# Graph attention layer with residual addition and layer normalisation

A Trainium2 kernel in raw Bass, and a series of changes to it. Each change is traced through the code, then its result is given.

The kernel computes masked graph attention over 4096 nodes of width 64, so `NB` is 32, `C` is 8, `T` is 4 and `U` is 8, and it adds `x` and normalises each row. A prologue splits `x` into fp16 parts, computes the scores and builds the weighted operand `g`. In each chunk the sync engine loads adjacency units into `ring`, the scalar engine cleans them, the vector engine codes them in `code`, the tensor engine transposes and multiplies them into `acc`, and the pool finishes and stores chunks 0 to 6 while the vector engine finishes chunk 7. Each handover is counted on a semaphore such as `clean_ready`, `code_ready`, `transposed`, `turned_ready`, `products_done`, `sums_taken` or `total_ready`. When `flag` is 1, every engine but the pool also runs a `general` block that recomputes all rows.

## The inputs

The reference program's inputs, by name, type and shape:

~~~text
x: float32 [4096, 64]
adj: int32 [4096, 4096]
L0_gnn_a: float32 [128, 1]
~~~

## The kernel

This version passes the check below.

~~~python
from contextlib import ExitStack
import concourse.bass as bass
from concourse import mybir
import numpy as np
ALU = mybir.AluOpType
ACT = mybir.ActivationFunctionType
AX_X = mybir.AxisListType.X
F32 = mybir.dt.float32
F16 = mybir.dt.float16
BF16 = mybir.dt.bfloat16
FP8 = mybir.dt.float8e4
I32 = mybir.dt.int32
RMAX = bass.bass_isa.ReduceOp.max
P = 128
SLOPE = 0.01
NEG_INF = -9000000000000000.0
EPS = 1e-5
ABOVE = 1.0
ABOVE_BYTE = 1.875
BELOW = float(np.array([0x00B80000], np.uint32).view(np.float32)[0])
BELOW_BYTE = -1.0
G_SCALE = 2048.0
MAX_SPREAD = 9.0
MIN_X, MAX_X = 0.5, 16.0
MAX_TOP = 60.0
def gat_layernorm(nc, x, adj, a, out):
    N, D = x.shape
    NB = N // P
    T = 4
    C = NB // T
    H = 2
    UW = N // H
    UB = UW // P
    U = T * H
    W = D + 1
    BANK = 512
    Q = 4
    HALF = NB // 2
    G = NB // 2
    x_b = x.rearrange("(g p q) d -> p g q d", p=P, q=2)
    out_b = out.rearrange("(g p q) d -> p g q d", p=P, q=2)
    adj_b = adj.rearrange("(g p q) j -> g q p j", p=P, q=2)
    a_row = a.rearrange("(a n) o -> o a n", a=2)
    a_col = a.rearrange("(a n) o -> n (a o)", a=2)
    with ExitStack() as ctx:
        def sb(name, shape, dt):
            return ctx.enter_context(nc.sbuf_tensor(name, shape, dt))
        def pb(name, shape, dt):
            return ctx.enter_context(nc.psum_tensor(name, shape, dt))
        def sem(name):
            return ctx.enter_context(nc.semaphore(name))
        CLEANS, CODES, TURNED = 4, 2, 2
        THRS = 2
        ring = sb("ring", [P, U, UW], I32)
        clean = sb("clean", [P, CLEANS, UW], BF16)
        thr = sb("thr", [P, THRS, N], BF16)
        code = sb("code", [P, CODES, UW], BF16)
        turned = sb("turned", [P, TURNED, UW], BF16)
        ident = sb("ident", [P, P], F32)
        ident16 = sb("ident16", [P, P], BF16)
        ident16h = sb("ident16h", [P, P], F16)
        ones = sb("ones", [P, P], F32)
        eps = sb("eps", [P, T], F32)
        inv_d = sb("inv_d", [P, T], F32)
        neg_half = sb("neg_half", [P, T], F32)
        xs = sb("xs", [P, NB, D], F32)
        d_all = sb("d_all", [P, N], F32)
        g = sb("g", [P, 2, NB, 2, W], F16)
        ns = sb("ns", [P, NB], F32)
        ratio = sb("ratio", [P, NB, 2], F32)
        mean_row = sb("mean_row", [P, D], F32)
        flag = sb("flag", [P, 1], I32)
        x16 = sb("x16", [P, NB, 2, D], F16)
        xt16 = sb("xt16", [P, N], F16)
        g32 = sb("g32", [P, 2, NB, W], F32)
        tree = sb("tree", [P, NB // 2, D], F32)
        a_rows = sb("a_rows", [P, 2, D], F32)
        a_cols = sb("a_cols", [P, 2], F32)
        a16 = sb("a16", [P, 2, 2], F16)
        a_rep = sb("a_rep", [P, 2, P], F16)
        sd = sb("sd", [P, 2, NB], F32)
        stats = sb("stats", [P, 4], F32)
        top = sb("top", [P, 4], F32)
        bias = sb("bias", [P, 2], F32)
        spread = sb("spread", [P, 6], F32)
        e12 = sb("e12", [P, 2, NB], F32)
        u = sb("u", [P, NB], F32)
        f = sb("f", [P, NB], F32)
        both = sb("both", [P, T, 2, 2 * W], F32)
        total = sb("total", [P, T, W], F32)
        empty = sb("empty", [P, T], F32)
        den = sb("den", [P, T], F32)
        rden = sb("rden", [P, T], F32)
        fill = sb("fill", [P, T, D], F32)
        full = sb("full", [P, T, D], F32)
        att = sb("att", [P, T, D], F32)
        z = sb("z", [P, T, D], F32)
        zsum = sb("zsum", [P, T], F32)
        mean = sb("mean", [P, T], F32)
        zc = sb("zc", [P, T, D], F32)
        sq = sb("sq", [P, T, D], F32)
        vsum = sb("vsum", [P, T], F32)
        vmean = sb("vmean", [P, T], F32)
        var = sb("var", [P, T], F32)
        rstd = sb("rstd", [P, T], F32)
        res = sb("res", [P, T, D], F32)
        spare = x16.rearrange("p b h d -> p (b h d)").bitcast(F32)
        last_total = spare[:, 0:T * W].rearrange("p (t w) -> p t w", t=T)
        last_full, last_z, last_res = (spare[:, T * (W + k * D):T * (W + (k + 1) * D)].rearrange("p (t d) -> p t d", t=T)
                                       for k in range(3))
        last_empty = sb("last_empty", [P, T], F32)
        last_den = sb("last_den", [P, T], F32)
        last_rden = sb("last_rden", [P, T], F32)
        last_stats = sb("last_stats", [P, T, 6], F32)
        last_mean_var = sb("last_mean_var", [P, T, 2], F32)
        last_var = sb("last_var", [P, T], F32)
        last_rstd = sb("last_rstd", [P, T], F32)
        gadj, ge, gt = (ring[:, k * H:(k + 1) * H, :].rearrange("p h w -> p (h w)") for k in range(3))
        ge, gt = ge.bitcast(F32), gt.bitcast(F32)
        gv = sb("gv", [P, 10], F32)
        gxt = gt[0:D, 0:BANK]
        gen_rep = gt[0:D, BANK:BANK + P]
        gx = att[:, 0, :]
        gy = sq
        pt = pb("pt", [P, 2, 2 * UW // 2], BF16)
        acc = pb("acc", [P, T, BANK], F32)
        def words(ap):
            return ap.bitcast(F32)
        def rows_of(ap, b):
            return ap[:, (b // 2) * 2 * P:(b // 2 + 1) * 2 * P].rearrange("p (i q) -> p q i", q=2)[:, b % 2, :]
        def early_bank(k):
            return acc[:, k, :] if k < T else pt[:, (k - T) // 2, :].bitcast(F32)[:, (k % 2) * BANK:(k % 2 + 1) * BANK]
        x_loaded = [sem(f"x_loaded{q}") for q in range(Q)]
        a_loaded = sem("a_loaded")
        zeroed = sem("zeroed")
        x_high = sem("x_high")
        x_low = [sem(f"x_low{q}") for q in range(Q)]
        a16_step = sem("a16_step")
        a_rep_ready = sem("a_rep_ready")
        x_transposed = sem("x_transposed")
        xt_copied = sem("xt_copied")
        sd_summed = sem("sd_summed")
        sd_ready = sem("sd_ready")
        ns_ready = sem("ns_ready")
        consts_ready = sem("consts_ready")
        d_summed = sem("d_summed")
        d_copied = sem("d_copied")
        stats_ready = sem("stats_ready")
        top_ready = sem("top_ready")
        bias_ready = sem("bias_ready")
        e_ready = sem("e_ready")
        e_scaled = sem("e_scaled")
        g32_ready = [sem(f"g32_ready{half}") for half in range(2)]
        g32_by_pool = sem("g32_by_pool")
        ghi_ready = [sem(f"ghi_ready{half}") for half in range(2)]
        glo_ready = [sem(f"glo_ready{half}") for half in range(2)]
        flag_step = sem("flag_step")
        flag_ready = sem("flag_ready")
        u_ready = sem("u_ready")
        f_ready = sem("f_ready")
        ratio_ready = sem("ratio_ready")
        tree_step = sem("tree_step")
        tree_ready = sem("tree_ready")
        mean_summed = sem("mean_summed")
        mean_ready = sem("mean_ready")
        unit_loaded = [sem(f"unit_loaded{m}") for m in range(U)]
        clean_ready = sem("clean_ready")
        thr_ready = sem("thr_ready")
        code_ready = sem("code_ready")
        transposed = sem("transposed")
        turned_ready = sem("turned_ready")
        products_done = sem("products_done")
        sums_taken = sem("sums_taken")
        total_ready = sem("total_ready")
        den_step = sem("den_step")
        rden_ready = sem("rden_ready")
        rows_step = sem("rows_step")
        z_ready = sem("z_ready")
        zsum_ready = sem("zsum_ready")
        sq_ready = sem("sq_ready")
        vsum_ready = sem("vsum_ready")
        rstd_ready = sem("rstd_ready")
        res_ready = sem("res_ready")
        res_stored = sem("res_stored")
        last_step = sem("last_step")
        last_var_ready = sem("last_var_ready")
        last_rstd_ready = sem("last_rstd_ready")
        last_res_ready = sem("last_res_ready")
        last_stored = sem("last_stored")
        gen_ready = sem("gen_ready")
        gen_xt = sem("gen_xt")
        gen_d = sem("gen_d")
        gen_loaded = sem("gen_loaded")
        gen_step = sem("gen_step")
        gen_masked = sem("gen_masked")
        gen_weights = sem("gen_weights")
        gen_turned = sem("gen_turned")
        gen_copied = sem("gen_copied")
        gen_summed = sem("gen_summed")
        gen_var = sem("gen_var")
        gen_dev = sem("gen_dev")
        gen_res = sem("gen_res")
        gen_stored = sem("gen_stored")
        block = ctx.enter_context(nc.Block())
        def general(eng):
            eng.wait_ge(flag_ready, 1)
            return eng.If(eng.value_load(flag[0:1, 0:1], min_val=0, max_val=1) > 0)
        def unit(c, m):
            return (c, m) if m < U else (c + 1, m - U)
        def at(c, m, back=0):
            n = c * U + (m + 1 - back)
            return None if isinstance(n, int) and n < 1 else n
        def pairs(ap):
            return ap.rearrange("p (g q) d -> p g q d", q=2)
        def tile_rows(c, t):
            return adj_b[c * (T // 2) + t // 2, t % 2]
        def tile(c, t):
            n = c * T + t
            return slice(n, n + 1) if isinstance(n, int) else bass.ds(n, 1)
        @block.sync
        def _(sp):
            bq = NB // Q
            for q in range(Q):
                sp.dma_start(pairs(xs)[:, q * bq // 2:(q + 1) * bq // 2], x_b[:, q * bq // 2:(q + 1) * bq // 2])\
                    .then_inc(x_loaded[q], 16)
            def load(c, m):
                sp.dma_start(ring[:, m, :], tile_rows(c, m // H)[:, (m % H) * UW:(m % H + 1) * UW])\
                    .then_inc(unit_loaded[m], 16)
            for m in range(U):
                load(0, m)
            with sp.Fori(1, C) as c:
                for m in range(U):
                    sp.wait_ge(clean_ready, c * U + (m + 1 - U))
                    load(c, m)
            for t in range(T):
                sp.wait_ge(last_res_ready, t + 1)
                sp.dma_start(out_b[:, (C - 1) * (T // 2) + t // 2, t % 2, :], last_res[:, t, :])\
                    .then_inc(last_stored, 16)
            sp.wait_ge(last_stored, T * 16)
            with general(sp):
                def load_tile(k):
                    sp.dma_start(gadj, adj.rearrange("(k p) j -> k p j", p=P)[k]).then_inc(gen_loaded, 16)
                    sp.dma_start(gx, x.rearrange("(k p) d -> k p d", p=P)[k]).then_inc(gen_loaded, 16)
                def store_tile(k):
                    sp.wait_ge(gen_res, k + 1)
                    sp.dma_start(out.rearrange("(k p) d -> k p d", p=P)[k], gy[:, 3, :]).then_inc(gen_stored, 16)
                    sp.wait_ge(gen_stored, (k + 1) * 16)
                load_tile(0)
                with sp.Fori(0, NB - 1) as k:
                    store_tile(k)
                    load_tile(k + 1)
                store_tile(NB - 1)
        @block.tensor
        def _(pe):
            def products_wait(c, m):
                pe.wait_ge(turned_ready, at(c, m))
                if m % H == 0:
                    pe.wait_ge(sums_taken, c * T + (m // H + 1))
            def transposes(c, m, then=None):
                c, m = unit(c, m)
                pe.wait_ge(code_ready, at(c, m))
                if at(c, m, 2) is not None:
                    pe.wait_ge(turned_ready, at(c, m, 2))
                for b in range(UB):
                    if then and b == UB - 1:
                        products_wait(*unit(*then))
                    last = nc.tensor.transpose(pt[:, m % 2, b * P:(b + 1) * P],
                                               rows_of(code[:, m % CODES, :], b), ident16[:, :])
                last.then_inc(transposed, 1)
            def products(c, m):
                t = m // H
                for b in range(UB):
                    blk = (m % H) * UB + b
                    planes = turned[:, m % TURNED, b * P:(b + 1) * P].bitcast(FP8).rearrange("p (i h) -> p h i", h=2)
                    nc.tensor.matmul(acc[:, t, 0:2 * W], planes[:, 1, :],
                                     g[:, 0, blk, :, :].rearrange("p h w -> p (h w)"),
                                     start=(blk == 0), stop=(blk == NB - 1), skip_group_check=True)
                    last = nc.tensor.matmul(acc[:, t, 2 * W:4 * W], planes[:, 0, :],
                                            g[:, 1, blk, :, :].rearrange("p h w -> p (h w)"),
                                            start=False, stop=(blk == NB - 1), skip_group_check=True)
                last.then_inc(products_done, 1)
            pe.wait_ge(consts_ready, 8)
            for q in range(Q):
                pe.wait_ge(x_high, q + 1)
                pe.wait_ge(x_low[q], 1)
                for b in range(NB // Q):
                    last = nc.tensor.transpose(early_bank(q).bitcast(F16)[:, b * P:(b + 1) * P],
                                               x16[:, q * (NB // Q) + b, :, :].rearrange("p h d -> p (h d)"),
                                               ident16h[:, :])
                last.then_inc(x_transposed, 1)
            pe.wait_ge(a_rep_ready, 2)
            for q in range(Q):
                pe.wait_ge(xt_copied, q + 1)
                for b in range(q * NB // Q, (q + 1) * NB // Q):
                    last = nc.tensor.matmul(early_bank(7)[:, 4 * b:4 * b + 4], xt16[:, b * P:(b + 1) * P],
                                            a16[:, :, :].rearrange("p h a -> p (h a)"), start=True, stop=True)
            last.then_inc(sd_summed, 1)
            in_order = xt16.rearrange("p (g q i) -> p g i q", q=2, i=P)
            for k in range(N // BANK):
                if k >= 3:
                    pe.wait_ge(d_copied, k - 2)
                for h in range(2):
                    last = nc.tensor.matmul(early_bank(T + k % 3), a_rep[:, h, :], in_order[:, 2 * k:2 * k + 2],
                                            start=(h == 0), stop=(h == 1))
                last.then_inc(d_summed, 1)
            pe.wait_ge(tree_ready, 1)
            nc.tensor.matmul(early_bank(T - 1)[:, 0:D], ones[:, :], tree[:, 0, :], start=True, stop=True)\
                .then_inc(mean_summed, 1)
            pe.wait_ge(d_copied, N // BANK)
            pe.wait_ge(sd_ready, 1)
            pe.wait_ge(mean_ready, 1)
            transposes(0, 0)
            transposes(0, 1)
            for m in range(H):
                pe.wait_ge(glo_ready[m], 2)
                products_wait(0, m)
                products(0, m)
            transposes(0, 2)
            transposes(0, 3, (0, 2))
            for m in range(2, U):
                products(0, m)
                transposes(0, m + 2, (0, m + 1))
            with pe.Fori(1, C - 1) as c:
                for m in range(U):
                    products(c, m)
                    transposes(c, m + 2, (c, m + 1))
            for m in range(U):
                products(C - 1, m)
                if m + 2 < U:
                    transposes(C - 1, m + 2, (C - 1, m + 1))
                elif m + 1 < U:
                    products_wait(C - 1, m + 1)
            with general(pe):
                pe.wait_ge(gen_ready, 1)
                for k in range(N // BANK):
                    if k >= 1:
                        pe.wait_ge(gen_d, 2 * k)
                    for b in range(4):
                        last = nc.tensor.transpose(rows_of(early_bank(T)[0:D, :], b), xs[:, 4 * k + b, :],
                                                   ident[:, :])
                    last.then_inc(gen_xt, 1)
                    pe.wait_ge(gen_d, 2 * k + 1)
                    nc.tensor.matmul(early_bank(T + 2), gen_rep[:, :], gxt[:, :], start=True, stop=True)\
                        .then_inc(gen_xt, 1)
                pe.wait_ge(gen_d, 2 * (N // BANK))
                with pe.Fori(0, NB) as k:
                    pe.wait_ge(gen_weights, k + 1)
                    for h in range(4):
                        if h >= 1:
                            pe.wait_ge(gen_copied, k * 4 + h)
                        for b in range(8):
                            last = nc.tensor.transpose(early_bank(T + b // 4)[:, (b % 4) * P:(b % 4 + 1) * P],
                                                       rows_of(ge, h * 8 + b), ident[:, :])
                        last.then_inc(gen_turned, 1)
                    pe.wait_ge(gen_copied, k * 4 + 4)
                    for b in range(NB):
                        last = nc.tensor.matmul(acc[:, 0, 0:D], gt[:, b * P:(b + 1) * P], xs[:, b, :],
                                                start=(b == 0), stop=(b == NB - 1))
                    last.then_inc(gen_summed, 1)
        @block.scalar
        def _(act):
            with nc.allow_non_contiguous_dma(reason="256 bytes of a"):
                act.dma_start(a_cols[0:D, :], a_col).then_inc(a_loaded, 16)
            with nc.allow_non_contiguous_dma(reason="256 bytes of a"):
                act.dma_start(a_cols[D:P, :], a_col).then_inc(a_loaded, 16)
            act.dma_start(a_rows[:, :, :], a_row.to_broadcast([P, 2, D])).then_inc(a_loaded, 16)
            def clean_adj(c, m):
                c, m = unit(c, m)
                act.wait_ge(unit_loaded[m], (c + 1) * 16)
                if at(c, m, CLEANS) is not None:
                    act.wait_ge(code_ready, at(c, m, CLEANS))
                nc.scalar.activation(clean[:, m % CLEANS, :], ring[:, m, :], ACT.Relu).then_inc(clean_ready, 1)
            AHEAD = 3
            def turn(c, m):
                act.wait_ge(transposed, at(c, m))
                if at(c, m, TURNED) is not None:
                    act.wait_ge(products_done, at(c, m, TURNED))
                nc.scalar.copy(words(turned[:, m % TURNED, :]), words(pt[:, m % 2, :])).then_inc(turned_ready, 1)
            for q in range(Q):
                act.wait_ge(x_transposed, q + 1)
                nc.scalar.copy(words(xt16[:, q * (N // Q):(q + 1) * (N // Q)]), early_bank(q)).then_inc(xt_copied, 1)
            def copy_d(k):
                act.wait_ge(d_summed, k + 1)
                nc.scalar.copy(d_all[:, k * BANK:(k + 1) * BANK], early_bank(T + k % 3)).then_inc(d_copied, 1)
            for k in range(2):
                copy_d(k)
            act.wait_ge(bias_ready, 2)
            nc.scalar.activation(e12[:, 0, :], sd[:, 1, :], ACT.Exp, bias=bias[:, 0:1], scale=1.0)\
                .then_inc(e_ready, 1)
            nc.scalar.activation(e12[:, 1, :], sd[:, 1, :], ACT.Exp, bias=bias[:, 1:2], scale=SLOPE)\
                .then_inc(e_ready, 1)
            for k in range(2, N // BANK):
                copy_d(k)
            act.wait_ge(u_ready, 1)
            nc.scalar.activation(f[:, :], u[:, :], ACT.Exp, scale=1.0 - SLOPE).then_inc(f_ready, 1)
            act.wait_ge(f_ready, 1)
            nc.scalar.mul(ratio[:, :, 0], f[:, :], BELOW_BYTE / ABOVE_BYTE).then_inc(ratio_ready, 1)
            act.wait_ge(mean_summed, 1)
            nc.scalar.copy(mean_row[:, :], early_bank(T - 1)[:, 0:D]).then_inc(mean_ready, 1)
            for m in range(AHEAD):
                clean_adj(0, m)
            def chunk(c, last=False):
                for m in range(U):
                    turn(c, m)
                    if not (last and m + AHEAD >= U):
                        clean_adj(c, m + AHEAD)
            chunk(0)
            with act.Fori(1, C - 1) as c:
                chunk(c)
            chunk(C - 1, last=True)
            with general(act):
                with act.Fori(0, NB) as k:
                    act.wait_ge(gen_masked, k + 1)
                    nc.scalar.activation(ge, ge, ACT.Exp, bias=gv[:, 2:3], scale=1.0,
                                         accum_out=gv[:, 3:4]).then_inc(gen_weights, 1)
                    act.wait_ge(gen_var, k + 1)
                    nc.scalar.activation(gv[:, 8:9], gv[:, 7:8], ACT.Sqrt).then_inc(gen_dev, 1)
        def rows_out(eng, ops, c, link):
            eng.wait_ge(rden_ready, c + 1)
            link(ops.tensor_tensor(fill[:, :, :], mean_row[:, :].unsqueeze(1).to_broadcast([P, T, D]),
                                   empty[:, :].unsqueeze(2).to_broadcast([P, T, D]), ALU.mult))
            link(ops.tensor_tensor(full[:, :, :], total[:, :, 0:D], fill[:, :, :], ALU.add))
            link(ops.tensor_tensor(att[:, :, :], full[:, :, :], rden[:, :].unsqueeze(2).to_broadcast([P, T, D]),
                                   ALU.mult))
            rows = slice(c * T, (c + 1) * T) if isinstance(c, int) else bass.ds(c * T, T)
            ops.tensor_tensor(z[:, :, :], att[:, :, :], xs[:, rows, 0:D], ALU.add).then_inc(z_ready, 1)
        def centre(eng, ops, c, link):
            eng.wait_ge(zsum_ready, c + 1)
            link(ops.tensor_tensor(mean[:, :], zsum[:, :], inv_d[:, :], ALU.mult))
            link(ops.tensor_tensor(zc[:, :, :], z[:, :, :], mean[:, :].unsqueeze(2).to_broadcast([P, T, D]),
                                   ALU.subtract))
            ops.tensor_tensor(sq[:, :, :], zc[:, :, :], zc[:, :, :], ALU.mult).then_inc(sq_ready, 1)
        ROWS_STEPS = 9
        @block.vector
        def _(dve):
            def threshold(c, t):
                c, t = (c, t) if t < T else (c + 1, t - T)
                if at(c, t * H + H - 1, THRS * H) is not None:
                    dve.wait_ge(code_ready, at(c, t * H + H - 1, THRS * H))
                nc.vector.tensor_scalar(thr[:, t % THRS, :], d_all[:, :], ns[:, tile(c, t)], BELOW,
                                        ALU.is_gt, ALU.max).then_inc(thr_ready, 1)
            def combine(c, m):
                t, half = m // H, slice((m % H) * UW, (m % H + 1) * UW)
                dve.wait_ge(thr_ready, c * T + (t + 1))
                dve.wait_ge(clean_ready, at(c, m))
                if at(c, m, CODES) is not None:
                    dve.wait_ge(transposed, at(c, m, CODES))
                nc.vector.tensor_tensor(code[:, m % CODES, :], clean[:, m % CLEANS, :], thr[:, t % THRS, half],
                                        ALU.min).then_inc(code_ready, 1)
            def take_sums(c, t):
                dve.wait_ge(products_done, at(c, t * H + H - 1))
                if t == 0 and not (isinstance(c, int) and c == 0):
                    dve.wait_ge(total_ready, c)
                nc.vector.tensor_tensor(both[:, t, :, :],
                                        acc[:, t, 0:4 * W].rearrange("p (w k) -> p w k", w=2),
                                        ratio[:, tile(c, t), :].rearrange("p o w -> p (o w)").unsqueeze(2)
                                        .to_broadcast([P, 2, 2 * W]), ALU.mult).then_inc(sums_taken, 1)
            def recip_den(c):
                dve.wait_ge(total_ready, c + 1)
                nc.vector.tensor_scalar(empty[:, :], total[:, :, D], 0.0, None, ALU.is_equal).then_inc(den_step, 1)
                dve.wait_ge(den_step, c * 2 + 1)
                nc.vector.scalar_tensor_tensor(out=den[:, :], in0=empty[:, :], scalar=float(N), in1=total[:, :, D],
                                               op0=ALU.mult, op1=ALU.add).then_inc(den_step, 1)
                dve.wait_ge(den_step, c * 2 + 2)
                nc.vector.reciprocal(rden[:, :], den[:, :]).then_inc(rden_ready, 1)
            def sum_z(c):
                dve.wait_ge(z_ready, c + 1)
                nc.vector.tensor_reduce(zsum[:, :], z[:, :, :], AX_X, ALU.add).then_inc(zsum_ready, 1)
            def sum_sq(c):
                dve.wait_ge(sq_ready, c + 1)
                nc.vector.tensor_reduce(vsum[:, :], sq[:, :, :], AX_X, ALU.add).then_inc(vsum_ready, 1)
            dve.sem_inc(sums_taken, T)
            for q in range(Q):
                dve.wait_ge(x_loaded[q], 16)
                bs = slice(q * (NB // Q), (q + 1) * (NB // Q))
                nc.vector.tensor_copy(x16[:, bs, 0, :], xs[:, bs, :]).then_inc(x_high, 1)
                if q == 1:
                    dve.wait_ge(a_loaded, 48)
                    nc.vector.tensor_copy(a16[:, 0, :], a_cols[:, :]).then_inc(a16_step, 1)
                    dve.wait_ge(a16_step, 1)
                    nc.vector.tensor_tensor(a16[:, 1, :], a_cols[:, :], a16[:, 0, :], ALU.subtract).then_inc(a16_step, 1)
                    dve.wait_ge(a16_step, 2)
                    for h in range(2):
                        nc.vector.tensor_copy(a_rep[:, h, :], a16[:, h, 1:2].to_broadcast([P, P])).then_inc(a_rep_ready, 1)
                if q % 2 == 1:
                    dve.wait_ge(x_high, q + 1)
                    nc.vector.tensor_tensor(x16[:, bs, 1, :], xs[:, bs, :], x16[:, bs, 0, :],
                                            ALU.subtract).then_inc(x_low[q], 1)
            nc.vector.tensor_reduce(stats[:, 2:3], xs[:, :, :], mybir.AxisListType.XY, ALU.max,
                                    apply_absolute_value=True)
            dve.wait_ge(sd_summed, 1)
            nc.vector.tensor_reduce(sd[:, :, :], early_bank(7)[:, 0:4 * NB].rearrange("p (b h a) -> p a b h", h=2, a=2),
                                    AX_X, ALU.add).then_inc(sd_ready, 1)
            dve.wait_ge(sd_ready, 1)
            nc.vector.tensor_reduce(stats[:, 0:1], sd[:, 1, :], AX_X, ALU.max)
            nc.vector.tensor_reduce(stats[:, 3:4], sd[:, 0, :], AX_X, ALU.max)
            nc.vector.tensor_reduce(stats[:, 1:2], sd[:, 1, :], AX_X, ALU.min, negate=True).then_inc(stats_ready, 1)
            nc.vector.tensor_scalar(ns[:, :], sd[:, 0, :], -1.0, None, ALU.mult).then_inc(ns_ready, 1)
            dve.wait_ge(top_ready, 1)
            nc.vector.tensor_scalar(bias[:, 0:1], top[:, 0:1], -1.0, None, ALU.mult).then_inc(bias_ready, 1)
            nc.vector.tensor_scalar(bias[:, 1:2], top[:, 0:1], -SLOPE, None, ALU.mult).then_inc(bias_ready, 1)
            nc.vector.tensor_scalar(u[:, :], sd[:, 0, :], top[:, 0:1], None, ALU.add).then_inc(u_ready, 1)
            dve.wait_ge(e_ready, 2)
            nc.vector.tensor_scalar(e12[:, :, :], e12[:, :, :], G_SCALE, None, ALU.mult).then_inc(e_scaled, 1)
            dve.wait_ge(e_scaled, 1)
            nc.vector.tensor_copy(g32[:, :, :, D], e12[:, :, :]).then_inc(e_scaled, 1)
            def scale_x(w, half):
                bs = slice(half * HALF, (half + 1) * HALF)
                nc.vector.tensor_tensor(g32[:, w, bs, 0:D], xs[:, bs, :],
                                        e12[:, w, bs].unsqueeze(2).to_broadcast([P, HALF, D]),
                                        ALU.mult).then_inc(g32_ready[half], 1)
            def high_part(w, half):
                bs = slice(half * HALF, (half + 1) * HALF)
                if (w, half) == (1, 1):
                    dve.wait_ge(g32_by_pool, 1)
                else:
                    dve.wait_ge(g32_ready[half], w + 1)
                nc.vector.tensor_copy(g[:, w, bs, 0, :], g32[:, w, bs, :]).then_inc(ghi_ready[half], 1)
            for w in range(2):
                scale_x(w, 0)
                dve.wait_ge(e_scaled, 2)
                high_part(w, 0)
            dve.wait_ge(d_copied, N // BANK)
            dve.wait_ge(ns_ready, 1)
            threshold(0, 0)
            combine(0, 0)
            combine(0, 1)
            scale_x(0, 1)
            high_part(0, 1)
            high_part(1, 1)
            dve.wait_ge(ghi_ready[1], 2)
            nc.vector.tensor_tensor(g[:, 1, HALF:NB, 1, :], g32[:, 1, HALF:NB, :], g[:, 1, HALF:NB, 0, :],
                                    ALU.subtract).then_inc(glo_ready[1], 1)
            dve.wait_ge(ratio_ready, 1)
            def raise_flag():
                nc.vector.tensor_scalar(spread[:, 0:1], top[:, 0:1], top[:, 1:2], MAX_SPREAD, ALU.add,
                                        ALU.is_le).then_inc(flag_step, 1)
                nc.vector.tensor_scalar(spread[:, 1:2], top[:, 2:3], MIN_X, None, ALU.is_ge).then_inc(flag_step, 1)
                nc.vector.tensor_scalar(spread[:, 2:3], top[:, 0:1], top[:, 3:4], MAX_TOP, ALU.add,
                                        ALU.is_le).then_inc(flag_step, 1)
                dve.wait_ge(flag_step, 3)
                nc.vector.scalar_tensor_tensor(out=spread[:, 3:4], in0=top[:, 2:3], scalar=MAX_X,
                                               in1=spread[:, 1:2], op0=ALU.is_le,
                                               op1=ALU.mult).then_inc(flag_step, 1)
                nc.vector.tensor_tensor(spread[:, 4:5], spread[:, 0:1], spread[:, 2:3],
                                        ALU.mult).then_inc(flag_step, 1)
                dve.wait_ge(flag_step, 5)
                nc.vector.tensor_tensor(spread[:, 5:6], spread[:, 3:4], spread[:, 4:5],
                                        ALU.mult).then_inc(flag_step, 1)
                dve.wait_ge(flag_step, 6)
                nc.vector.tensor_scalar(flag[:, :], spread[:, 5:6], -1.0, 1.0, ALU.mult,
                                        ALU.add).then_inc(flag_ready, 1)
            def chunk(c, first=False, last=False):
                for m in range(U):
                    if not (first and m < 2):
                        combine(c, m)
                    if m % H == 0 and not (last and m // H + 1 == T):
                        threshold(c, m // H + 1)
                    if m in (1, 3) and not first:
                        take_sums(c - 1, T - 2 + m // 2)
                    if not first:
                        if m == 4:
                            recip_den(c - 1)
                        if m == 6:
                            sum_z(c - 1)
                        if m == 7:
                            sum_sq(c - 1)
                    elif m == 3:
                        raise_flag()
                    if m in (5, 7):
                        take_sums(c, m // 2 - 2)
                    if last and m == 7:
                        last_rows(0)
            done = [0]
            def link(ins):
                done[0] += 1
                ins.then_inc(last_step, 1)
                dve.wait_ge(last_step, done[0])
            def last_rows(t):
                one = slice(t, t + 1)
                dve.wait_ge(sums_taken, T + (C - 1) * T + t + 1)
                link(nc.vector.tensor_tensor(both[:, t, 0, :], both[:, t, 0, :], both[:, t, 1, :], ALU.add))
                link(nc.vector.tensor_tensor(last_total[:, t, :], both[:, t, 0, 0:W], both[:, t, 0, W:2 * W],
                                             ALU.add))
                link(nc.vector.tensor_scalar(last_empty[:, one], last_total[:, t, D:W], 0.0, None, ALU.is_equal))
                link(nc.vector.scalar_tensor_tensor(out=last_den[:, one], in0=last_empty[:, one], scalar=float(N),
                                                    in1=last_total[:, t, D:W], op0=ALU.mult, op1=ALU.add))
                nc.vector.reciprocal(last_rden[:, one], last_den[:, one])
                link(nc.vector.scalar_tensor_tensor(out=last_full[:, t, :], in0=mean_row[:, :],
                                                    scalar=last_empty[:, one], in1=last_total[:, t, 0:D],
                                                    op0=ALU.mult, op1=ALU.add))
                link(nc.vector.scalar_tensor_tensor(out=last_z[:, t, :], in0=last_full[:, t, :],
                                                    scalar=last_rden[:, one], in1=xs[:, (C - 1) * T + t, :],
                                                    op0=ALU.mult, op1=ALU.add))
                link(nc.vector.bn_stats(last_stats[:, t, :], last_z[:, t, :]))
                link(nc.vector.bn_aggr(last_mean_var[:, t, :], last_stats[:, t, :]))
                nc.vector.tensor_scalar(last_var[:, one], last_mean_var[:, t, 1:2], EPS, None,
                                        ALU.add).then_inc(last_var_ready, 1)
            def last_scale(t):
                dve.wait_ge(last_rstd_ready, t + 1)
                nc.vector.tensor_scalar(last_res[:, t, :], last_z[:, t, :], last_mean_var[:, t, 0:1],
                                        last_rstd[:, t:t + 1], ALU.subtract, ALU.mult).then_inc(last_res_ready, 1)
            chunk(0, first=True)
            with dve.Fori(1, C - 1) as c:
                chunk(c)
            chunk(C - 1, last=True)
            last_rows(1)
            take_sums(C - 1, 2)
            last_scale(0)
            last_rows(2)
            last_scale(1)
            take_sums(C - 1, 3)
            last_scale(2)
            last_rows(3)
            last_scale(3)
            with general(dve):
                dve.wait_ge(clean_ready, C * U)
                nc.vector.tensor_copy(gen_rep, a_cols[0:D, 1:2].to_broadcast([D, P])).then_inc(gen_ready, 1)
                for k in range(N // BANK):
                    dve.wait_ge(gen_xt, 2 * k + 1)
                    nc.vector.tensor_copy(gxt, early_bank(T)[0:D, :]).then_inc(gen_d, 1)
                    dve.wait_ge(gen_xt, 2 * k + 2)
                    nc.vector.tensor_copy(d_all[:, k * BANK:(k + 1) * BANK], early_bank(T + 2)).then_inc(gen_d, 1)
                dve.wait_ge(gen_d, 2 * (N // BANK))
                STEPS = 16
                with dve.Fori(0, NB) as k:
                    chain = [0]
                    def glink(ins):
                        chain[0] += 1
                        ins.then_inc(gen_step, 1)
                        dve.wait_ge(gen_step, k * STEPS + chain[0])
                    dve.wait_ge(gen_loaded, (k + 1) * 32)
                    glink(nc.vector.tensor_tensor(gy[:, 0, :], gx, a_rows[:, 0, :], ALU.mult))
                    glink(nc.vector.tensor_reduce(gv[:, 0:1], gy[:, 0, :], AX_X, ALU.add))
                    glink(nc.vector.tensor_scalar(gt, d_all[:, :], gv[:, 0:1], None, ALU.add))
                    glink(nc.vector.scalar_tensor_tensor(out=ge, in0=gt, scalar=SLOPE, in1=gt,
                                                         op0=ALU.mult, op1=ALU.max))
                    glink(nc.vector.scalar_tensor_tensor(out=gt, in0=gadj, scalar=0.0, in1=ge,
                                                         op0=ALU.is_gt, op1=ALU.mult))
                    glink(nc.vector.tensor_scalar(ge, gadj, 0.0, -1.0, ALU.is_gt, ALU.add))
                    glink(nc.vector.scalar_tensor_tensor(out=ge, in0=ge, scalar=-NEG_INF, in1=gt,
                                                         op0=ALU.mult, op1=ALU.add))
                    glink(nc.vector.tensor_reduce(gv[:, 1:2], ge, AX_X, ALU.max))
                    nc.vector.tensor_scalar(gv[:, 2:3], gv[:, 1:2], -1.0, None, ALU.mult).then_inc(gen_masked, 1)
                    for h in range(4):
                        dve.wait_ge(gen_turned, k * 4 + h + 1)
                        nc.vector.tensor_copy(gt[:, h * 1024:(h + 1) * 1024],
                                              pt[:, 0, :].bitcast(F32)).then_inc(gen_copied, 1)
                    dve.wait_ge(gen_summed, k + 1)
                    glink(nc.vector.reciprocal(gv[:, 4:5], gv[:, 3:4]))
                    glink(nc.vector.scalar_tensor_tensor(out=gy[:, 1, :], in0=acc[:, 0, 0:D], scalar=gv[:, 4:5],
                                                         in1=gx, op0=ALU.mult, op1=ALU.add))
                    glink(nc.vector.tensor_reduce(gv[:, 5:6], gy[:, 1, :], AX_X, ALU.add))
                    glink(nc.vector.tensor_scalar(gv[:, 6:7], gv[:, 5:6], -1.0 / D, None, ALU.mult))
                    glink(nc.vector.tensor_scalar(gy[:, 2, :], gy[:, 1, :], gv[:, 6:7], None, ALU.add))
                    glink(nc.vector.tensor_tensor(gy[:, 0, :], gy[:, 2, :], gy[:, 2, :], ALU.mult))
                    glink(nc.vector.tensor_reduce(gv[:, 5:6], gy[:, 0, :], AX_X, ALU.add))
                    nc.vector.tensor_scalar(gv[:, 7:8], gv[:, 5:6], 1.0 / D, EPS, ALU.mult,
                                            ALU.add).then_inc(gen_var, 1)
                    dve.wait_ge(gen_dev, k + 1)
                    glink(nc.vector.reciprocal(gv[:, 9:10], gv[:, 8:9]))
                    nc.vector.tensor_scalar(gy[:, 3, :], gy[:, 2, :], gv[:, 9:10], None, ALU.mult).then_inc(gen_res, 1)
                    assert chain[0] == STEPS
        @block.gpsimd
        def _(pool):
            for square in (ident16h, ident16, ident):
                nc.gpsimd.memset(square[:, :], 0.0).then_inc(zeroed, 1)
            nc.gpsimd.memset(ones[:, :], 1.0).then_inc(consts_ready, 1)
            nc.gpsimd.memset(ratio[:, :, 1], 1.0).then_inc(consts_ready, 1)
            nc.gpsimd.memset(eps[:, :], EPS).then_inc(consts_ready, 1)
            nc.gpsimd.memset(inv_d[:, :], 1.0 / D).then_inc(consts_ready, 1)
            nc.gpsimd.memset(neg_half[:, :], -0.5).then_inc(consts_ready, 1)
            pool.wait_ge(zeroed, 3)
            for square in (ident16h, ident16, ident):
                nc.gpsimd.affine_select(out=square[:, :], in_=square[:, :], compare_op=ALU.not_equal, fill=1.0,
                                        base=0, pattern=[[-1, P]], channel_multiplier=1).then_inc(consts_ready, 1)
            for q in (0, 2):
                pool.wait_ge(x_high, q + 1)
                bs = slice(q * (NB // Q), (q + 1) * (NB // Q))
                nc.gpsimd.tensor_tensor(x16[:, bs, 1, :], xs[:, bs, :], x16[:, bs, 0, :],
                                        ALU.subtract).then_inc(x_low[q], 1)
            pool.wait_ge(x_high, Q)
            half = NB // 2
            nc.gpsimd.tensor_tensor(tree[:, :, :], xs[:, 0:half, :], xs[:, half:NB, :], ALU.add).then_inc(tree_step, 1)
            pool.wait_ge(stats_ready, 1)
            nc.gpsimd.partition_all_reduce(top[:, :], stats[:, :], P, RMAX).then_inc(top_ready, 1)
            steps = 1
            while half > 1:
                half //= 2
                pool.wait_ge(tree_step, steps)
                ins = nc.gpsimd.tensor_tensor(tree[:, 0:half, :], tree[:, 0:half, :], tree[:, half:2 * half, :],
                                              ALU.add)
                ins.then_inc(tree_step if half > 1 else tree_ready, 1)
                steps += 1
            for half, w in ((0, 0), (0, 1), (1, 0)):
                if half == 1:
                    pool.wait_ge(g32_ready[0], 2)
                    nc.gpsimd.tensor_tensor(g32[:, 1, HALF:NB, 0:D], xs[:, HALF:NB, :],
                                            e12[:, 1, HALF:NB].unsqueeze(2).to_broadcast([P, HALF, D]),
                                            ALU.mult).then_inc(g32_by_pool, 1)
                pool.wait_ge(ghi_ready[half], w + 1)
                bs = slice(half * HALF, (half + 1) * HALF)
                nc.gpsimd.tensor_tensor(g[:, w, bs, 1, :], g32[:, w, bs, :], g[:, w, bs, 0, :],
                                        ALU.subtract).then_inc(glo_ready[half], 1)
            pool.wait_ge(mean_ready, 1)
            def deviation(c, link):
                pool.wait_ge(vsum_ready, c + 1)
                link(nc.gpsimd.tensor_tensor(vmean[:, :], vsum[:, :], inv_d[:, :], ALU.mult))
                link(nc.gpsimd.tensor_tensor(var[:, :], vmean[:, :], eps[:, :], ALU.add))
                nc.gpsimd.tensor_tensor(rstd[:, :], var[:, :], neg_half[:, :], ALU.pow).then_inc(rstd_ready, 1)
                pool.wait_ge(rstd_ready, c + 1)
            def chunk(c, first=False):
                chain = [0]
                def link(ins):
                    chain[0] += 1
                    ins.then_inc(rows_step, 1)
                    pool.wait_ge(rows_step, c * ROWS_STEPS + chain[0])
                pool.wait_ge(sums_taken, c * T + 2 * T)
                link(nc.gpsimd.tensor_tensor(both[:, :, 0, :], both[:, :, 0, :], both[:, :, 1, :], ALU.add))
                nc.gpsimd.tensor_tensor(total[:, :, :], both[:, :, 0, 0:W], both[:, :, 0, W:2 * W],
                                        ALU.add).then_inc(total_ready, 1)
                rows_out(pool, nc.gpsimd, c, link)
                centre(pool, nc.gpsimd, c, link)
                deviation(c, link)
                if not first:
                    pool.wait_ge(res_stored, c * 16)
                link(nc.gpsimd.tensor_tensor(res[:, :, :], zc[:, :, :],
                                             rstd[:, :].unsqueeze(2).to_broadcast([P, T, D]), ALU.mult))
                pool.dma_start(out_b[:, bass.ds(c * (T // 2), T // 2)], pairs(res)).then_inc(res_stored, 16)
                assert chain[0] == ROWS_STEPS
            chunk(0, first=True)
            with pool.Fori(1, C - 1) as c:
                chunk(c)
            for t in range(T):
                pool.wait_ge(last_var_ready, t + 1)
                nc.gpsimd.tensor_tensor(last_rstd[:, t:t + 1], last_var[:, t:t + 1], neg_half[:, t:t + 1],
                                        ALU.pow).then_inc(last_rstd_ready, 1)
            pool.wait_ge(res_stored, (C - 1) * 16)
def kernel(x, adj, L0_gnn_a):
    import numpy as _np
    import concourse.bacc as _bacc
    from concourse import mybir as _mybir
    from concourse.bass_utils import run_bass_kernel_spmd as _run
    nc = _bacc.Bacc("TRN2", target_bir_lowering=False, num_devices=1)
    arrays, args = {}, []
    for name, value in (("x", x), ("adj", adj), ("a", L0_gnn_a)):
        value = _np.ascontiguousarray(value)
        arrays[f"in_{name}"] = value
        args.append(nc.dram_tensor(f"in_{name}", value.shape, _mybir.dt.from_np(value.dtype),
                                   kind="ExternalInput").ap())
    out = nc.dram_tensor("out_0", tuple(x.shape), _mybir.dt.float32, kind="ExternalOutput").ap()
    gat_layernorm(nc, *args, out)
    result = _run(nc, [arrays], core_ids=[0])
    return result.results[0]["out_0"]
~~~

## The check

Each version is built for the chip and then run in the instruction-level simulator with its race detector on. The run must end, and the outputs must be finite and agree with the reference within bounds. A version can fail by a data race (a PSUM bank conflict among them), a semaphore race, a deadlock, NaN or inf, wrong values, a read of memory that it has not written, or a refusal by the build. The simulator fills memory that was never written with NaN and refuses most reads of bytes that still belong to an earlier tile.

## Change 1, to the kernel above

~~~diff
--- before.py
+++ after.py
@@ -571,6 +571,7 @@
                         take_sums(c, m // 2 - 2)
                     if last and m == 7:
                         last_rows(0)
+                        last_scale(0)
             done = [0]
             def link(ins):
                 done[0] += 1
@@ -605,12 +606,11 @@
                 chunk(c)
             chunk(C - 1, last=True)
             last_rows(1)
+            last_scale(1)
             take_sums(C - 1, 2)
-            last_scale(0)
             last_rows(2)
-            last_scale(1)
+            last_scale(2)
             take_sums(C - 1, 3)
-            last_scale(2)
             last_rows(3)
             last_scale(3)
             with general(dve):
@@ -709,7 +709,7 @@
                 link(nc.gpsimd.tensor_tensor(var[:, :], vmean[:, :], eps[:, :], ALU.add))
                 nc.gpsimd.tensor_tensor(rstd[:, :], var[:, :], neg_half[:, :], ALU.pow).then_inc(rstd_ready, 1)
                 pool.wait_ge(rstd_ready, c + 1)
-            def chunk(c, first=False):
+            with pool.Fori(0, C - 1) as c:
                 chain = [0]
                 def link(ins):
                     chain[0] += 1
@@ -722,20 +722,15 @@
                 rows_out(pool, nc.gpsimd, c, link)
                 centre(pool, nc.gpsimd, c, link)
                 deviation(c, link)
-                if not first:
-                    pool.wait_ge(res_stored, c * 16)
                 link(nc.gpsimd.tensor_tensor(res[:, :, :], zc[:, :, :],
                                              rstd[:, :].unsqueeze(2).to_broadcast([P, T, D]), ALU.mult))
                 pool.dma_start(out_b[:, bass.ds(c * (T // 2), T // 2)], pairs(res)).then_inc(res_stored, 16)
+                pool.wait_ge(res_stored, (c + 1) * 16)
                 assert chain[0] == ROWS_STEPS
-            chunk(0, first=True)
-            with pool.Fori(1, C - 1) as c:
-                chunk(c)
             for t in range(T):
                 pool.wait_ge(last_var_ready, t + 1)
                 nc.gpsimd.tensor_tensor(last_rstd[:, t:t + 1], last_var[:, t:t + 1], neg_half[:, t:t + 1],
                                         ALU.pow).then_inc(last_rstd_ready, 1)
-            pool.wait_ge(res_stored, (C - 1) * 16)
 def kernel(x, adj, L0_gnn_a):
     import numpy as _np
     import concourse.bacc as _bacc
~~~

Each `last_scale(t)` now directly follows `last_rows(t)`, and the pool runs its chunks in one loop from 0 that waits on `res_stored` after each store. Two things are to be checked: whether all that the pool needs before raising `last_rstd_ready` precedes `last_scale` in the vector engine's order, and whether each `res_stored` wait keeps `res` intact until its store has landed.

`last_scale(0)` waits for `last_rstd_ready` 1, which the pool raises after chunk 6 and `last_var_ready` 1. Chunk 6 needs `sums_taken` 6 * 4 + 8 = 32: the initial `T` plus 28 takes, the last being `take_sums(6, 3)` at `m` 3 of the final chunk. `recip_den(6)` at `m` 4, `sum_z(6)` at `m` 6 and `sum_sq(6)` at `m` 7 supply `rden_ready`, `zsum_ready` and `vsum_ready` 7, and `last_rows(0)` supplies `last_var_ready`. All precede `last_scale(0)`. Each later `last_scale(t)` adds only the need for the `last_rows(t)` before it. The tensor engine's final products need `sums_taken` 31 and 32, already reached, so the takes of tiles 2 and 3 are served.

Each store adds 16 to `res_stored` and is followed by `pool.wait_ge(res_stored, (c + 1) * 16)`. One store is in flight at a time, so the count is reached only when that store has landed. The next write of `res` comes an iteration later. Seven trips end at 112, which covers every pool store.

Verdict: it passes the check.

Result: the version passed the check.

## Change 2, on top of change 1

~~~diff
--- before.py
+++ after.py
@@ -150,8 +150,7 @@
         bias_ready = sem("bias_ready")
         e_ready = sem("e_ready")
         e_scaled = sem("e_scaled")
-        g32_ready = [sem(f"g32_ready{half}") for half in range(2)]
-        g32_by_pool = sem("g32_by_pool")
+        g32_ready = sem("g32_ready")
         ghi_ready = [sem(f"ghi_ready{half}") for half in range(2)]
         glo_ready = [sem(f"glo_ready{half}") for half in range(2)]
         flag_step = sem("flag_step")
@@ -508,26 +507,19 @@
                 bs = slice(half * HALF, (half + 1) * HALF)
                 nc.vector.tensor_tensor(g32[:, w, bs, 0:D], xs[:, bs, :],
                                         e12[:, w, bs].unsqueeze(2).to_broadcast([P, HALF, D]),
-                                        ALU.mult).then_inc(g32_ready[half], 1)
-            def high_part(w, half):
+                                        ALU.mult).then_inc(g32_ready, 1)
+            for half in range(2):
                 bs = slice(half * HALF, (half + 1) * HALF)
-                if (w, half) == (1, 1):
-                    dve.wait_ge(g32_by_pool, 1)
-                else:
-                    dve.wait_ge(g32_ready[half], w + 1)
-                nc.vector.tensor_copy(g[:, w, bs, 0, :], g32[:, w, bs, :]).then_inc(ghi_ready[half], 1)
-            for w in range(2):
-                scale_x(w, 0)
-                dve.wait_ge(e_scaled, 2)
-                high_part(w, 0)
-            dve.wait_ge(d_copied, N // BANK)
-            dve.wait_ge(ns_ready, 1)
-            threshold(0, 0)
-            combine(0, 0)
-            combine(0, 1)
-            scale_x(0, 1)
-            high_part(0, 1)
-            high_part(1, 1)
+                for w in range(2):
+                    scale_x(w, half)
+                    dve.wait_ge(e_scaled, 2)
+                    dve.wait_ge(g32_ready, 2 * half + w + 1)
+                    nc.vector.tensor_copy(g[:, w, bs, 0, :], g32[:, w, bs, :]).then_inc(ghi_ready[half], 1)
+                if half == 0:
+                    dve.wait_ge(d_copied, N // BANK)
+                    dve.wait_ge(ns_ready, 1)
+                    threshold(0, 0)
+                combine(0, half)
             dve.wait_ge(ghi_ready[1], 2)
             nc.vector.tensor_tensor(g[:, 1, HALF:NB, 1, :], g32[:, 1, HALF:NB, :], g[:, 1, HALF:NB, 0, :],
                                     ALU.subtract).then_inc(glo_ready[1], 1)
@@ -693,11 +685,6 @@
                 ins.then_inc(tree_step if half > 1 else tree_ready, 1)
                 steps += 1
             for half, w in ((0, 0), (0, 1), (1, 0)):
-                if half == 1:
-                    pool.wait_ge(g32_ready[0], 2)
-                    nc.gpsimd.tensor_tensor(g32[:, 1, HALF:NB, 0:D], xs[:, HALF:NB, :],
-                                            e12[:, 1, HALF:NB].unsqueeze(2).to_broadcast([P, HALF, D]),
-                                            ALU.mult).then_inc(g32_by_pool, 1)
                 pool.wait_ge(ghi_ready[half], w + 1)
                 bs = slice(half * HALF, (half + 1) * HALF)
                 nc.gpsimd.tensor_tensor(g[:, w, bs, 1, :], g32[:, w, bs, :], g[:, w, bs, 0, :],
~~~

The vector engine now computes all four parts of `g32` under one semaphore `g32_ready`, `g32_by_pool` is removed, and `combine(0, 1)` moves after the second half's copies. Two things are to be checked: whether every slice of `g32`, column `D` included, is complete before it is read into `g`, and whether the waits on `ghi_ready`, `glo_ready` and `code_ready` can all be met in the new order.

`scale_x` writes columns 0 to `D` - 1 of a slice of `g32` and adds 1 to `g32_ready`. The four calls come in the order (`half`, `w`) = (0, 0), (0, 1), (1, 0), (1, 1), and the copy after each waits for `2 * half + w + 1`, that is 1, 2, 3 and 4. Column `D` comes from the copy of `e12` that makes `e_scaled` 2, and every copy into `g` waits for that. Each slice is therefore complete when it is read. The pool subtracts only after `ghi_ready`, hence after the same waits.

The copies bring both `ghi_ready` semaphores to 2. The pool answers with two increments of `glo_ready[0]` and one of `glo_ready[1]`; the vector engine's own subtraction adds the second, so the tensor engine's waits for 2 are met. `combine(0, 1)` needs `thr_ready` 1 and `clean_ready` 2. The scalar engine does its first three cleanings before any `turn`, so no product is needed for them. `code_ready` then reaches 2, and `transposes(0, 1)` proceeds.

Verdict: it passes the check.

Result: the version passed the check.

## Change 3, to the kernel above

~~~diff
--- before.py
+++ after.py
@@ -722,8 +722,6 @@
                 rows_out(pool, nc.gpsimd, c, link)
                 centre(pool, nc.gpsimd, c, link)
                 deviation(c, link)
-                if not first:
-                    pool.wait_ge(res_stored, c * 16)
                 link(nc.gpsimd.tensor_tensor(res[:, :, :], zc[:, :, :],
                                              rstd[:, :].unsqueeze(2).to_broadcast([P, T, D]), ALU.mult))
                 pool.dma_start(out_b[:, bass.ds(c * (T // 2), T // 2)], pairs(res)).then_inc(res_stored, 16)
~~~

The change removes the pool's wait on `res_stored` that stood, in every chunk but the first, before the write of `res`. Two things are to be checked: whether the store of the previous chunk has finished reading `res` before the next `tensor_tensor` writes it, and whether the remaining wait on `res_stored` at the end covers every store the pool issued.

The pool's store reads `res` and adds 16 to `res_stored` on completion. Chunk 0 issues its store after the ninth `rows_step` link and ends; chunk 1 starts at once. The waits from there to its write of `res` are on `sums_taken`, `rden_ready`, `zsum_ready`, `vsum_ready`, `rstd_ready` and `rows_step`. None of the instructions that raise these waits for the store.

Thus when chunk 1 executes `link(nc.gpsimd.tensor_tensor(res[:, :, :], zc[:, :, :],` the pool has awaited 0 of the 16 counts of the first store. `res` has a single buffer, so the write covers the very bytes being read. The Trainium skill's page "DMA: Bandwidth & Descriptors" says that only the full completion count shows that a DMA has finished; here, having issued the store earlier from the same engine does not order the pool's `tensor_tensor` after it. The write of `res` races with that store's read.

The closing wait is for `(C - 1) * 16` = 112, which is the sum of the seven stores. It covers them all, but it comes after every overwrite of `res`.

Verdict: it fails with a data race.

Result: the version failed with a data race.

~~~text
RaceCondition: Single-core race (core 0)
WRITE(res) without proper synchronization with prior op READ(res) that updates res_stored to 16, but this WRITE only waited on res_stored >= 0. The prior op is SDMA packets on SWDGE queue 0 (qPoolDynamic) engines 0,1,2,3,4,5,6,7,8,9,10,11,12,13,14,15 (#0 on engine 0).
Prior Instruction I-2624 :  PL DMACopy wait:S[rows_step]>=9 out=[dt.float32@out_0_set:[[128, 128], [16384, 2], [1, 128]]] in=[dt.float32@res_set:[[256, 128], [128, 2], [1, 128]]] queue=qPoolDynamic mode=Copy oob_is_err=True cce_op=AluOpType.bypass single_packet=False ant_dge_precooked=False  update:S[res_stored]+=16
[cut]
~~~

## Change 4, on top of change 2

~~~diff
--- before.py
+++ after.py
@@ -309,14 +309,12 @@
             pe.wait_ge(sd_ready, 1)
             pe.wait_ge(mean_ready, 1)
             transposes(0, 0)
-            transposes(0, 1)
-            for m in range(H):
-                pe.wait_ge(glo_ready[m], 2)
-                products_wait(0, m)
-                products(0, m)
-            transposes(0, 2)
-            transposes(0, 3, (0, 2))
-            for m in range(2, U):
+            pe.wait_ge(glo_ready[0], 2)
+            transposes(0, 1, (0, 0))
+            products(0, 0)
+            transposes(0, 2, (0, 1))
+            pe.wait_ge(glo_ready[1], 2)
+            for m in range(1, U):
                 products(0, m)
                 transposes(0, m + 2, (0, m + 1))
             with pe.Fori(1, C - 1) as c:
@@ -696,7 +694,7 @@
                 link(nc.gpsimd.tensor_tensor(var[:, :], vmean[:, :], eps[:, :], ALU.add))
                 nc.gpsimd.tensor_tensor(rstd[:, :], var[:, :], neg_half[:, :], ALU.pow).then_inc(rstd_ready, 1)
                 pool.wait_ge(rstd_ready, c + 1)
-            with pool.Fori(0, C - 1) as c:
+            def chunk(c, first=False):
                 chain = [0]
                 def link(ins):
                     chain[0] += 1
~~~

The tensor engine's first chunk interleaves `transposes` and `products` in a new order, and the pool's loop header becomes `def chunk(c, first=False)`. Two things are to be checked: whether each `products` call follows the `turned_ready` and `glo_ready` counts it depends on, and whether the pool's chunk body is emitted for every chunk whose `total_ready` the vector engine awaits.

`transposes(0, 1, (0, 0))` holds its last block for `turned_ready` 1, which follows from `transposes(0, 0)`, and for `sums_taken` 1, where the vector engine has already added 4. `glo_ready[0]` at 2 covers blocks 0 to 15 for `products(0, 0)`; `glo_ready[1]` at 2 stands before `products(0, 1)`, which reads blocks 16 to 31. The tensor engine's order holds.

`total_ready` is raised on one line, inside the pool's chunk body. In the version it starts from, a `Fori` header emitted that body and no pool line called `chunk`. Under `def chunk(c, first=False):` it emits nothing, and the pool goes straight on to wait for `last_var_ready` 1.

In chunk 1 the vector engine runs `combine(1, 4)`, making `code_ready` 13, and enters `recip_den(0)`, which waits for `total_ready` 1 at count 0. The tensor engine then waits for `code_ready` 14, the scalar engine, with 16 units cleaned, for `transposed` 14, and the sync engine for `clean_ready` 17. The pool's `last_var_ready` lies behind the stuck vector engine. Nothing moves.

Verdict: it deadlocks.

Result: the version deadlocked.

~~~text
DeadlockException: Deadlock detected!
simulate(): machine quiescent with 10 timeline(s) still parked — deadlock:
  The program has branches, so an instruction said to be still to come may never run.
  Core 0: DVE is stuck at I-2193 (TensorScalarPtr, kernel.py:457): total_ready (Sem155) is 0 and must be >= 1. Nothing found on this core adds to it.
  Core 0: PL is stuck at I-2599 (TensorTensor, kernel.py:717): last_var_ready (Sem167) is 0 and must be >= 1. DVE I-2336 (TensorScalarPtr, kernel.py:588) would add 1, but comes 65 instructions after I-2193, where DVE is stuck; 3 more instructions would add to it.
[cut]
~~~

## Change 5, to the kernel above

~~~diff
--- before.py
+++ after.py
@@ -210,6 +210,7 @@
         def at(c, m, back=0):
             n = c * U + (m + 1 - back)
             return None if isinstance(n, int) and n < 1 else n
+        EARLY = list(range(T - 1))
         def pairs(ap):
             return ap.rearrange("p (g q) d -> p g q d", q=2)
         def tile_rows(c, t):
@@ -232,12 +233,11 @@
                 for m in range(U):
                     sp.wait_ge(clean_ready, c * U + (m + 1 - U))
                     load(c, m)
-            for t in range(T):
-                sp.wait_ge(last_res_ready, t + 1)
-                sp.dma_start(out_b[:, (C - 1) * (T // 2) + t // 2, t % 2, :], last_res[:, t, :])\
-                    .then_inc(last_stored, 16)
-            sp.wait_ge(last_stored, T * 16)
+            sp.wait_ge(last_res_ready, T)
+            sp.dma_start(out_b[:, (C - 1) * (T // 2):C * (T // 2)], pairs(last_res)).then_inc(last_stored, 16)
+            sp.wait_ge(last_stored, 16)
             with general(sp):
+                sp.wait_ge(res_stored, (C - 1) * 16)
                 def load_tile(k):
                     sp.dma_start(gadj, adj.rearrange("(k p) j -> k p j", p=P)[k]).then_inc(gen_loaded, 16)
                     sp.dma_start(gx, x.rearrange("(k p) d -> k p d", p=P)[k]).then_inc(gen_loaded, 16)
~~~

The final four stores of `last_res` become one DMA after `last_res_ready` reaches `T`, the general path on `sp` first waits on `res_stored`, and an unused list `EARLY` is added. Two things are to be checked: whether `pairs(last_res)` matches the sliced `out_b` row for row, and whether the awaited counts of `last_stored` and `res_stored` equal what their DMAs deliver.

`last_res` is `[P, T, D]`, and `pairs` splits its four tiles into two groups of two, giving `[128, 2, 2, 64]`. `out_b[:, (C - 1) * (T // 2):C * (T // 2)]` is groups 14 and 15 with the same shape. Tile `t` goes to group 14 + `t // 2` and place `t % 2`, row 256 * group + 2 * partition + place. `x_b` uses the same pairing, so the `xs[:, (C - 1) * T + t, :]` added in `last_rows` belongs to that row. Each `last_scale` adds 1 to `last_res_ready`; waiting for `T` = 4 puts all four writes before the DMA, and no later line writes `last_res`.

One DMA adds 16 to `last_stored`, and the wait is for 16. `res_stored` receives seven stores of 16, and `(C - 1) * 16` = 112 matches. The pool emits them outside any `general` block and needs nothing from the sync engine beyond loads already issued, so the wait is met and orders them before every `store_tile`. With `flag` 0 it is skipped, and the pool's own closing wait still covers them. `EARLY` emits no instruction.

Verdict: it passes the check.

Result: the version passed the check.
